# Grouped-query causal attention with distance bias, gated by a quantized feed-forward network

A Trainium2 kernel in Tile, and a series of changes to it. Each change is traced through the code, then its result is given.

The kernel first runs the dequantized feed-forward layer and stores its gate in DRAM, then runs twelve projections (one key/value and two query projections for each pair of key/value groups), and then attention in numbered steps. Operands are split into a high and a low half, and `mm3` adds three matmuls into PSUM for each product. ScalarE does most copies and the activations, VectorE most of the low halves, GpSimd much of the normalizing, and the sync queue the loads, stores and DMA transposes. Each projection half is finished by callbacks that `finish_step` takes from `finishing` by a clock, which advances once per tile and later once per attention step. Tile orders the engines and gives out the slots, while `tc.manual_schedule` lists all five engines.

## The inputs

The reference program's inputs, by name, type and shape:

~~~text
L0_attn_x: float32 [1, 1024, 512]
L0_attn_Wq: float32 [4096, 512]
L0_attn_Wk: float32 [1024, 512]
L0_attn_Wv: float32 [1024, 512]
L0_attn_Wo: float32 [512, 4096]
L0_attn_q_norm_w: float32 [128]
L0_attn_k_norm_w: float32 [128]
L0_ffn_gate_w: int32 [512, 1792]
L0_ffn_gate_z: int32 [4, 1792]
L0_ffn_gate_s: float32 [4, 1792]
L0_ffn_up_w: int32 [512, 1792]
L0_ffn_up_z: int32 [4, 1792]
L0_ffn_up_s: float32 [4, 1792]
L0_ffn_down_w: int32 [1792, 512]
L0_ffn_down_z: int32 [14, 512]
L0_ffn_down_s: float32 [14, 512]
~~~

## The kernel

This version passes the check below. Parts that the changes do not touch are left out, as marked.

~~~python
import math
from contextlib import ExitStack
import numpy as np
import concourse.bass as bass
import concourse.tile as tile
from concourse import mybir
from concourse.masks import make_identity
from concourse._compat import with_exitstack
F32 = mybir.dt.float32
F32R = mybir.dt.float32r
F16 = mybir.dt.float16
BF16 = mybir.dt.bfloat16
I32 = mybir.dt.int32
AF = mybir.ActivationFunctionType
ALU = mybir.AluOpType
AX = mybir.AxisListType
PSUM = bass.MemoryType.PSUM
DRAM = bass.MemoryType.DRAM
P = 128
S = 1024
DM = 512
H = 32
HKV = 8
NH = 4
HD = 128
FF = 1792
NI = FF // P
NT = S // P
HT = NT // 2
KT = DM // P
WARM = 40
QB = 256
NQT = QB // P
MAGIC = 0x5F3759DF
Q_SCALE = 2.0**11
P_SCALE = 2.0**14
V_SCALE = 2.0**14
X_SCALE = 2.0**4
W_SCALE = 2.0**14
FIRST_ORDER = ((3,), (2,), (1,), (0,))
ORDER = ((2,), (3,), (0,), (1,))
LAST_ORDER = ((2,), (3,), (1,), (0,))
AV_LAG = 9
KEYS_STEP = 4
VALUES_STEP = 24
LAST_ROOTS = {1: 24, 0: 36}
LAST_PAIRS = {4: 46, 5: 78, 6: 110, 7: 142, 2: 174, 3: 221, 0: 224, 1: 229}
LAST_QUERIES = {4: 217, 5: 219, 6: 225, 7: 227, 2: 233, 3: 235, 0: 241, 1: 243}
WO_SPLIT = 6
WO_SCALE = 8
WO_LOAD = 10
GATE_LOADS = [211, 219, 235, 251]
GATE_SUMS = [227, 235, 251, 259]
PF_BUFS = 5
P16_BUFS = 5
OH_BUFS = 8
_START = 2 ** (-(2 ** (-(math.log2(H) - 3))))
SLOPES = np.array([_START * _START**i for i in range(H)], dtype=np.float32)
STEEPER = [float(SLOPES[i]) / float(SLOPES[NH - 1]) for i in range(NH)]
@with_exitstack
def attention_gated_by_ffn_kernel(ctx, tc, x, gu_w, gu_z, gu_s, dn_w, dn_z, dn_s, wq, wkv, wo, qnw, knw, out):
    nc = tc.nc
    ve, se, ge, te, sp = nc.vector, nc.scalar, nc.gpsimd, nc.tensor, nc.sync
    const = ctx.enter_context(tc.tile_pool(name="const", bufs=1))
    dram = ctx.enter_context(tc.tile_pool(name="scratch", bufs=1, space=DRAM))
    psum = []
    def ps2(name):
        return psum[0].tile([P, 2, 512], F32, tag="s", name=name)
    def ps1(tag, name):
        return psum[0].tile([P, 512], F32, tag=tag, name=name)
    def rsqrt_seed(v, y):
        ve.tensor_scalar(y.bitcast(I32), v.bitcast(I32), 1, None, ALU.logical_shift_right)
        ve.tensor_scalar(y.bitcast(I32), y.bitcast(I32), -1, MAGIC, ALU.mult, ALU.add)
    def rsqrt(pool, v, y, name, meanwhile):
        t = pool.tile([P, v.shape[1]], F32, name=f"{name}_t")
        se.activation(y, v, AF.Sqrt)
        meanwhile()
        ve.reciprocal(y, y)
        ve.scalar_tensor_tensor(t, v, -0.5, y, ALU.mult, ALU.mult)
        ve.tensor_tensor(t, t, y, ALU.mult)
        ve.scalar_tensor_tensor(y, t, 1.5, y, ALU.add, ALU.mult)
    def split_r(src, hi, lo, meanwhile=lambda: None):
        se.copy(hi, src)
        meanwhile()
        ve.tensor_tensor(lo, src, hi.bitcast(F32) if hi.dtype == F32R else hi, ALU.subtract)
    def mm3(ps, lhs, rhs, first, last):
        (lh, ll), (rh, rl) = lhs, rhs
        te.matmul(ps, lhsT=lh, rhs=rh, start=first, stop=False)
        te.matmul(ps, lhsT=lh, rhs=rl, start=False, stop=False)
        te.matmul(ps, lhsT=ll, rhs=rh, start=False, stop=last)
    ident = const.tile([P, P], F32, name="ident")
    make_identity(nc, ident)
    ones_bf = const.tile([P, P], BF16, name="ones_bf")
    ve.memset(ones_bf, 1.0)
    rv = const.tile([P, HKV], F32, name="rv")
    swo = const.tile([P, HKV], F32, name="swo")
    swo16 = const.tile([P, HKV], BF16, name="swo16")
    sg = const.tile([P, HKV], F32, name="sg")
    isg = const.tile([P, HKV], F32, name="isg")
    rvs = const.tile([P, HKV], F32, name="rvs")
    wn = const.tile([P, HD], F32, name="wn")
    cs = const.tile([P, NH], F32, name="cs")
    rc = const.tile([P, 1], F32, name="rc")
    eps = const.tile([P, 3 * HKV // 2, NH], F32, name="eps")
    steep = const.tile([P, NH], F32, name="steep")
    for i in range(NH):
        ve.memset(steep[:, i : i + 1], (STEEPER[i] / Q_SCALE) ** 2)
    gsT = const.tile([P, NI, 2, KT], F32, name="gsT")
    kd = [dram.tile([P, 2, NT, 2 * HD], F16, name=f"kd{i}") for i in range(HKV // 2)]
    vd = [dram.tile([P, NT, 2 * HD], F16, name=f"vd{g}") for g in range(HKV)]
    qd = [dram.tile([NT, P, 2 * NH * HD], F16, name=f"qd{g}") for g in range(HKV)]
    ald = [dram.tile([1, 2 * HD], F32, name=f"ald{i}") for i in range(HKV // 2)]
    gd = dram.tile([NT, P, DM], F32, name="gd")
    left = ExitStack()
    xp = left.enter_context(tc.tile_pool(name="xnT", bufs=1))
    xth = xp.tile([P, KT, S], F16, name="xth")
    xtl = xp.tile([P, KT, S], F16, name="xtl")
    wp = left.enter_context(tc.tile_pool(name="w", bufs=1))
    wide = ctx.enter_context(tc.tile_pool(name="wide", bufs=2, side="right"))
    ffn = ExitStack()
    fp = ffn.enter_context(tc.tile_pool(name="ffn", bufs=1, side="right"))
    h = fp.tile([P, NI, S], F32, name="h")
    gp = ffn.enter_context(tc.tile_pool(name="gu", bufs=2, side="right"))
    fpsum = ffn.enter_context(tc.tile_pool(name="ffn_psum", bufs=4, space=PSUM))
    def pair(name):
        return fpsum.tile([P, 2, 512], F32, tag="pair", name=name)
    gu_raw, gu_int = {}, {}
    z16 = gp.tile([NI, KT * 256], F16, name="z16", bufs=1)
    pick = gp.tile([NI, NI, P], F16, name="pick", bufs=1)
    def gu_zeros():
        zt = gp.tile([NI, KT, 256], I32, tag="wi", name="zt", bufs=3)
        sp.dma_start(zt, gu_z.rearrange("k n c -> n k c"))
        se.copy(pick, ident[:NI, :NI].unsqueeze(2).to_broadcast([NI, NI, P]))
        se.copy(z16, zt.rearrange("n k c -> n (k c)"))
    def gu_load(it):
        wi = gp.tile([P, KT, 256], I32, tag="wi", name=f"gui{it}", bufs=3)
# ... lines 137 to 142 left out
    def gu_spread(it):
        ps = pair(f"z_ps{it}")
        for k in range(2):
            te.matmul(ps[:, k, :], lhsT=pick[:, it, :], rhs=z16[:, k * 512 : k * 512 + 512], start=True, stop=True)
        gu_raw[it, "z"] = ps.rearrange("p a c -> p (a c)").rearrange("p (k c) -> p k c", k=KT)
    def gu_subtract(it, m=None):
        if it not in gu_int:
            gu_int[it] = gp.tile([P, KT, 256], F16, tag="wq", name=f"guq{it}", bufs=3)
        c = slice(0, 256) if m is None else slice(m * P, m * P + P)
        ve.tensor_tensor(gu_int[it][:, :, c], gu_raw[it][:, :, c], gu_raw[it, "z"][:, :, c], ALU.subtract)
    gu_sums, behind = {}, ([], [])
    def gu_scaled(unit, m, j, ps):
        it, tb = unit
        w = ps.shape[1]
        if j == 0:
            if tb is None or m == 0:
                tag = m if tb is None else (it + tb + 1) % 2
                two = gu_sums[unit, "tile"] = gp.tile([P, 2, S], F32, tag=("gs", "us")[tag], name=f"g{m}_{it}_{tb}")
# ... lines 161 to 170 left out
    def gu_first(m, banks):
        two = gp.tile([P, 2, S], F32, tag=("gs", "us")[m], name=f"g{m}_first")
# ... lines 173 to 176 left out
        def rest():
            a, b, c = parts
            ve.scalar_tensor_tensor(c, banks[3], gsT[:, 0, m, 3:4], c, ALU.mult, ALU.add)
            ge.tensor_tensor(a, a, b, ALU.add)
            ge.tensor_tensor(a, a, c, ALU.add)
        return rest
    def gu_total(unit, m):
        a = gu_sums[unit, m, 0]
        ge.tensor_tensor(a, a, gu_sums.pop((unit, m, 2)), ALU.add)
    def gu_gate(unit):
        a = gu_sums[unit, 0, 0]
        se.activation(a, a, AF.Silu)
    def gu_h(unit):
        it, tb = unit
        cols = slice(0, S) if tb is None else slice(tb * 512, tb * 512 + 512)
        engine = ge if tb is None and it % 2 else ve
        engine.tensor_tensor(h[:, it, cols], gu_sums.pop((unit, 0, 0)), gu_sums.pop((unit, 1, 0)), ALU.mult)
    def gu_finish(k):
        if behind[k]:
            (gu_gate, gu_h)[k](behind[k].pop(0))
    def gu_unit(it, tb, subtract=None, first=False, halfway=lambda: None, finish=True, meanwhile=lambda: None, total=True):
        unit = (it, tb)
        w = gu_int[it]
# ... lines 200 to 258 left out
    mv = [const.tile([P, HT, 2], F32, name=f"mv{i}") for i in range(2)]
    rstd, xs, xn, xt_ps, st = {}, {}, {}, {}, {}
    def ln_load(t):
        if t < HT:
            xs[t] = gp.tile([P, DM], F32, tag="dsi" if t % 2 else "dzi", name=f"xs{t}")
        else:
            k = t - HT
            xs[t] = h[:, NI - 2 + k // 2, (k % 2) * DM : (k % 2 + 1) * DM]
        sp.dma_start(xs[t], x[t * P : (t + 1) * P, :])
    def ln_stats(t):
        st[t] = const.tile([P, 6], F32, tag="st", name=f"st{t}", bufs=3)
        ve.bn_stats(st[t], xs[t])
    def ln_moments(t):
        ve.bn_aggr(mv[t // HT][:, t % HT, :], st.pop(t))
    def ln_rstd(half, meanwhile=lambda: None):
        var = const.tile([P, HT], F32, name=f"var{half}")
        ve.tensor_scalar(var, mv[half][:, :, 1], 1e-5, 1.0 / X_SCALE**2, ALU.add, ALU.mult)
        rstd[half] = const.tile([P, HT], F32, name=f"rstd{half}")
        rsqrt(const, var, rstd[half], f"ln{half}", meanwhile)
    def ln_norm(t):
        half, r = divmod(t, HT)
        xn[t] = gp.tile([P, DM], F32, tag="hl" if t % 2 else "hh", name=f"xn{t}", bufs=3)
        if t in (HT, HT + 1):
            if t == HT:
                shift = const.tile([P, HT], F32, name="shift")
# ... lines 284 to 288 left out
    def ln_transpose(t):
        xt_ps[t] = pair(f"xt_ps{t}")[:, 0, :].rearrange("p (j c) -> p j c", j=KT)
        for j in range(KT):
            te.transpose(xt_ps[t][:, j, :], xn[t][:, j * P : j * P + P], ident)
    def ln_split(t):
        cols = slice(t * P, (t + 1) * P)
        split_r(xt_ps[t], xth[:, :, cols], xtl[:, :, cols])
# ... lines 296 to 347 left out
    def dn_load(it):
        if it % 2 == 0:
            wi = gp.tile([P, 2, DM], I32, tag="wi", name=f"dni{it}", bufs=3)
            sp.dma_start(wi, dn_w[it * P : (it + 2) * P, :].rearrange("(t p) c -> p t c", p=P))
            dn_raw["pair"] = (wi, wi.bitcast(F32))
        zi = gp.tile([P, DM], I32, tag="dzi", name=f"dnz{it}")
        si = gp.tile([P, DM], F32, tag="dsi", name=f"dns{it}")
# ... lines 355 to 357 left out
    def dn_dequant(it, engine=ge):
        wi, wf, zi, si = dn_raw[it]
        ve.tensor_tensor(wf, wi, zi, ALU.subtract)
        engine.tensor_tensor(wf, wf, si, ALU.mult)
    def dn_split_w(it):
        if it % 2 == 0:
            wh = gp.tile([P, 2, DM], F32R, tag="wq", name=f"dnh{it}", bufs=3)
            wl = gp.tile([P, 2, DM], F32R, tag="dwl", name=f"dnl{it}")
# ... lines 366 to 368 left out
    def dn_split_h(it, tb):
        hh = gp.tile([P, 512], F32R, tag="hh", name=f"hh{it}_{tb}", bufs=3)
        hl = gp.tile([P, 512], F32R, tag="hl", name=f"hl{it}_{tb}", bufs=3)
        split_r(h[:, it, tb * 512 : tb * 512 + 512], hh, hl)
        dn_h_hl[it, tb] = (hh, hl)
    wo_raw = {}
    def wo_squares_load(g):
        wo_raw[g] = gp.tile([P, NH, DM], F32, tag=("gs", "us")[g % 2], name=f"wo_sq{g}")
        sp.dma_start(wo_raw[g], wo[g * NH * HD : (g + 1) * NH * HD, :].rearrange("(i p) c -> p i c", p=P))
    def wo_squares(g):
        w = wo_raw.pop(g).rearrange("p i c -> p (i c)")
        se.activation(w, w, AF.Square, accum_out=swo[:, g : g + 1])
    qwb = wp.tile([P, HD], F32, name="qwb")
    kwb = wp.tile([P, HD], F32, name="kwb")
    wm = wp.tile([P, 1], F32, name="wm")
    def norm_weights():
        sp.dma_start(qwb, qnw.partition_broadcast(P))
        sp.dma_start(kwb, knw.partition_broadcast(P))
        ve.tensor_tensor(wn, qwb, kwb, ALU.mult)
        ve.tensor_reduce(wm, wn, AX.X, ALU.max, apply_absolute_value=True)
        ve.tensor_scalar(wm, wm, 1e-5, None, ALU.max)
        for i in range(NH):
# ... lines 391 to 393 left out
        ve.tensor_scalar(wn, wn, wm, -Q_SCALE, ALU.mult, ALU.mult)
    clock, finishing = [0], {}
    def finish_step():
        for f in finishing.pop(clock[0], ()):
            f()
        clock[0] += 1
    def defer(steps, f):
        finishing.setdefault(clock[0] + steps, []).append(f)
    def spare(k, name):
        return (ps2 if k else pair)(name)[:, 0, :]
    class Projection:
        def __init__(self, k, kind, i):
            self.k, self.kind, self.i, self.name = k, kind, i, f"{kind}{i}"
            self.n = NH if kind == "q" else 2
            self.f, self.ss, self.inv = {}, {}, {}
            self.by_root = k < 3 * HKV // 2 - 2
        def load(self, j):
            if j == 0:
                self.raw = wide.tile([P, KT, 512], F32, tag="wide", name=f"w{self.name}")
            sp.dma_start(self.raw[:, j], (wq if self.kind == "q" else wkv)[self.i, :, j])
        def squares(self, i):
            if i == 0:
                self.sa = wp.tile([P, NH], F32, tag="sa", name=f"sa_{self.name}")
                self.sb = wp.tile([P, NH], BF16, tag="sb", name=f"sb_{self.name}")
                self.sq = wp.tile([P, KT, 256], BF16, tag="sq", name=f"sq_{self.name}")
            if i < self.n:
                se.activation(
                    self.sq[:, :, :HD], self.raw[:, :, i * HD : (i + 1) * HD], AF.Square, accum_out=self.sa[:, i : i + 1]
                )
                return
            se.copy(self.sb[:, : self.n], self.sa[:, : self.n])
            if self.kind == "kv":
                se.activation(self.sq, self.raw[:, :, 256:512], AF.Square)
        def norms(self):
            n = self.n
            pn = spare(self.k, f"n2_ps{self.k}")
            te.matmul(pn[:, 256 : 256 + n], lhsT=ones_bf, rhs=self.sb[:, :n], start=True, stop=True)
            if self.kind == "kv":
                for j in range(KT):
                    te.matmul(pn[:, :256], lhsT=ones_bf, rhs=self.sq[:, j, :], start=j == 0, stop=j == KT - 1)
            wo = pn[:, 384 : 384 + HKV]
            if self.k == len(projections) - 1:
                te.matmul(wo, lhsT=ones_bf, rhs=swo16, start=True, stop=True)
            self.am = wp.tile([P, NH], F32, tag="am", name=f"am_{self.name}", bufs=2)[:, :n]
            ve.tensor_scalar(self.am, pn[:, 256 : 256 + n], 1.0 / W_SCALE**2, 1e-30, ALU.mult, ALU.max)
            rsqrt_seed(self.am, self.am)
            self.eps = eps[:, self.k, :n]
            ve.scalar_tensor_tensor(self.eps, self.am, 1e-6 * X_SCALE**2, self.am, ALU.mult, ALU.mult)
            if self.kind == "q":
                ve.tensor_tensor(self.eps, self.eps, steep, ALU.mult)
            if self.k == len(projections) - 1:
                wo_factors(wo)
            if self.kind == "kv":
                self.al = wp.tile([P, 256], F32, tag="al", name=f"al{self.i}")
                ve.tensor_scalar(self.al, pn[:, :256], DM * (X_SCALE / V_SCALE) ** 2, 1e-30, ALU.mult, ALU.max)
                rsqrt_seed(self.al, self.al)
        def scale(self):
            if self.kind == "kv":
                sp.dma_start(ald[self.i], self.al[0:1, :])
                wv = self.raw[:, :, 256:512]
                ve.tensor_tensor(wv, wv, self.al.unsqueeze(1).to_broadcast([P, KT, 256]), ALU.mult)
        def factors(self):
            if self.kind == "kv":
                self.ri = wp.tile([P, 2], F32, tag="ri", name=f"ri{self.i}")
                sp.dma_start(self.ri, ald[self.i].rearrange("o (i p) -> p (o i)", p=P))
        def undo(self):
            if self.kind == "kv":
                ve.reciprocal(self.ri, self.ri)
                ve.tensor_scalar(rv[:, 2 * self.i : 2 * self.i + 2], self.ri, 1.0 / X_SCALE, None, ALU.mult)
        def split_head(self, i):
            if i == 0:
                self.wh = wp.tile([P, KT, 512], F16, tag="wh", name=f"wh_{self.name}", bufs=2)
                self.wl = wp.tile([P, KT, 512], F16, tag="wl", name=f"wl_{self.name}", bufs=2)
            c = slice(i * HD, (i + 1) * HD)
            se.activation(self.wh[:, :, c], self.raw[:, :, c], AF.Copy, scale=self.am[:, i : i + 1])
            self.behind(
                lambda: ve.scalar_tensor_tensor(
                    self.wl[:, :, c], self.raw[:, :, c], self.am[:, i : i + 1], self.wh[:, :, c], ALU.mult, ALU.subtract
                )
            )
        def behind(self, f):
            if self.k:
                defer(1, f)
            else:
                f()
        def split_values(self, i):
            s = (slice(None), slice(2 * i, 2 * i + 2), slice(256, 512))
            se.copy(self.wh[s], self.raw[s])
            self.behind(lambda: ve.tensor_tensor(self.wl[s], self.raw[s], self.wh[s], ALU.subtract))
        def tile(self, t):
            n, half, r = self.n, t // HT, t % HT
            if r == 0:
                self.f[half] = fq.tile([P, HT, n, HD], F32, tag="f", name=f"f_{self.name}_{half}", bufs=4)
                self.ss[half] = fq.tile([P, HT, n], F32, tag="ss", name=f"ss_{self.name}_{half}", bufs=3)
                self.jk = wp.tile([P, NH, HD], BF16, tag="jk", name=f"jk_{self.name}_{half}")
            ps = ps1("o" if t % 2 else "m", f"ps_{self.name}_{t}")
            rows = slice(t * P, (t + 1) * P)
            for j in range(KT):
                mm3(ps, (xth[:, j, rows], xtl[:, j, rows]), (self.wh[:, j, :], self.wl[:, j, :]), j == 0, j == KT - 1)
            se.copy(self.f[half][:, r], ps[:, : n * HD].rearrange("p (g d) -> p g d", g=n))
            for i in range(n):
                se.activation(
                    self.jk[:, i],
                    ps[:, i * HD : (i + 1) * HD],
                    AF.Square,
                    scale=STEEPER[i] / Q_SCALE if self.kind == "q" else 1.0,
                    accum_out=self.ss[half][:, r, i : i + 1],
                )
            if self.kind == "kv":
                if t == 0:
                    self.v16 = vp16.tile([P, 2, NT, 2, HD], F16, tag="v16", name=f"v16_{self.i}")
                v16 = self.v16[:, :, t]
                vp = ps[:, 256:512].rearrange("p (g d) -> p g d", g=2)
                se.copy(v16[:, :, 0, :], vp)
                defer(1, lambda: ve.tensor_tensor(v16[:, :, 1, :], vp, v16[:, :, 0, :], ALU.subtract))
                if t == NT - 1:
                    defer(3, self.store_values)
        def store_values(self):
            for i in range(2):
                sp.dma_start(vd[2 * self.i + i], self.v16[:, i].rearrange("p t a d -> p t (a d)"))
        def inverse(self, half):
            m = HT * self.n
            a = fq.tile([P, m], F32, tag="ms", name=f"ms_{self.name}_{half}")
            y = fq.tile([P, m], F32, tag="inv", name=f"inv_{self.name}_{half}")
            w = fq.tile([P, m], F32, tag="nwt", name=f"nwt_{self.name}_{half}")
            ve.scalar_tensor_tensor(
                a.rearrange("p (t g) -> p t g", t=HT),
                self.ss[half],
                1.0 / HD,
                self.eps.unsqueeze(1).to_broadcast([P, HT, self.n]),
                ALU.mult,
                ALU.add,
            )
            self.inv[half] = (y, a, w)
            if not self.by_root:
                rsqrt_seed(a, y)
        def root(self, half):
            y, a, w = self.inv[half]
            se.activation(y, a, AF.Sqrt)
        def newton(self, half, first):
            y, a, w = self.inv[half]
            if first and self.by_root:
                ve.reciprocal(y, y)
            ge.tensor_tensor(w, a, y, ALU.mult)
            ge.tensor_tensor(w, w, y, ALU.mult)
            ge.tensor_scalar(w, w, -0.5, 1.5, ALU.mult, ALU.add)
            ge.tensor_tensor(y, y, w, ALU.mult)
        def normalize(self, t):
            half, r, n = t // HT, t % HT, self.n
            f = self.f[half][:, r]
            ib = self.inv[half][0][:, n * r : n * r + n].unsqueeze(2).to_broadcast([P, n, HD])
            ge.tensor_tensor(f, f, ib, ALU.mult)
        def halves(self, t):
            f = self.f[t // HT][:, t % HT]
            n = self.n
            if self.kind == "q":
                a16 = fq.tile([P, 2, n, HD], F16, tag="a16", name=f"q16_{self.i}_{t}", bufs=5)
                hi, lo = a16[:, 0], a16[:, 1]
            else:
                a16 = fq.tile([P, 2, 2, HD], F16, tag="a16", name=f"k16_{self.i}_{t}", bufs=5)
                hi, lo = a16[:, :, 0, :], a16[:, :, 1, :]
                ve.tensor_tensor(f, f, wn.unsqueeze(1).to_broadcast([P, 2, HD]), ALU.mult)
            ve.tensor_copy(hi, f)
            ve.tensor_tensor(lo, f, hi, ALU.subtract)
            if self.k == len(projections) - 1:
                last_pairs[t] = a16
            else:
                defer(1, lambda: self.transposed(t, a16))
        def transposed(self, t, a16):
            tr = fq.tile([P, 2 * self.n, P], F16, tag="tr", name=f"tr_{self.name}_{t}", bufs=5)
            sp.dma_start_transpose(tr, a16.rearrange("p a g d -> p (a g d)"))
            defer(2, lambda: self.store(t, tr))
        def store(self, t, tr):
            if self.kind == "q":
                sp.dma_start(qd[self.i][t], tr.rearrange("p c t -> p (c t)"))
            else:
                sp.dma_start(kd[self.i][:, :, t, :], tr.rearrange("p (g a) t -> p g (a t)", g=2))
    projections = []
    for pr in range(HKV // 2):
        for kind, i in (("kv", pr), ("q", 2 * pr), ("q", 2 * pr + 1)):
            projections.append(Projection(len(projections), kind, i))
    def prepare(k, t):
        if k < len(projections):
            p = projections[k]
            if t == -1:
                for i in range(p.n + 1):
                    p.squares(i)
            elif t == 1:
                p.norms()
            elif t == 2:
                p.scale()
            elif t == 6:
                p.factors()
            if 2 <= t < 2 + p.n:
                p.split_head(t - 2)
            elif p.kind == "kv" and 4 <= t < 6:
                p.split_values(t - 4)
    def down_begin():
        dn_split_w(0)
        dn_split_h(0, 0)
        dn_dequant(1, ve)
# ... lines 595 to 616 left out
    for it in range(NI):
        for tb in range(2):
# ... lines 619 to 628 left out
            if it + 1 < NI:
                dn_split_h(it + 1, tb)
            wh, wl = dn_w_hl[it]
            hh, hl = dn_h_hl.pop((it, tb))
            for i in range(4):
                c = slice(i * P, i * P + P)
                mm3(acc[tb][i], (hh[:, c], hl[:, c]), (wh, wl), it == 0, it == NI - 1)
            if tb:
                if 0 <= it - 3 < HKV:
# ... lines 638 to 640 left out
                if it in (1, 2):
                    gu_total((NI - 1, None), it - 1)
                elif it == 3:
                    gu_finish(0)
                elif it == 4:
                    gu_finish(1)
                elif it == 5:
                    norm_weights()
                elif NI - 6 <= it < NI - 1:
                    prepare(0, 8 - NI + it)
                if it == NI - 2:
                    prepare(1, -1)
            if it == NI - 1:
                for i in range(4):
                    go = h[:, i, tb * 512 : tb * 512 + 512]
                    se.activation(go, acc[tb][i], AF.Silu)
                    sp.dma_start(gd[tb * 4 + i], go)
    ffn.close()
    psum.append(ctx.enter_context(tc.tile_pool(name="psum", bufs=2, space=PSUM)))
    vp16 = left.enter_context(tc.tile_pool(name="values", bufs=1))
    fq = ctx.enter_context(tc.tile_pool(name="finish", bufs=2, side="right"))
    ap1 = ctx.enter_context(tc.tile_pool(name="attn1", bufs=2, side="right"))
    pt_pool = ctx.enter_context(tc.tile_pool(name="attn_pT", bufs=2, side="right"))
    def queue_half(p, half):
        last = p is projections[-1]
        def due(steps, i, f):
            if last and i is None:
                c = TILES + LAST_ROOTS[half]
            elif last:
                c = TILES + LAST_PAIRS[half * HT + i] - 4
            else:
                c = clock[0] + (i or 0)
            finishing.setdefault(c + steps, []).append(f)
        due(0, None, lambda: p.inverse(half))
        if p.by_root:
            due(1, None, lambda: p.root(half))
            due(2, None, lambda: p.newton(half, True))
        else:
            for i in range(3):
                due((i + 1) // 2, None, lambda i=i: p.newton(half, i == 0))
        later = int(p.by_root)
        for i in range(HT):
            t = half * HT + i
            due(4 + later, i, lambda t=t: p.halves(t))
            due(2 + later, i, lambda t=t: p.normalize(t))
    NB = S // QB
    blocks = [(g, qbs) for g in range(HKV) for qbs in (FIRST_ORDER if g == 0 else ORDER if g < HKV - 1 else LAST_ORDER)]
    units = [(g, qb, hh) for g, qbs in blocks for hh in range(NH) for qb in qbs]
    kT, vT, qT, woh, wol = {}, {}, {}, {}, {}
    trel, pT, oT, wor = {}, {}, {}, {}
    def load_keys(g):
        kT[g] = ap1.tile([P, NT, 2, P], F16, tag="kT", name=f"kT{g}")
        sp.dma_start(kT[g].rearrange("p t a k -> p t (a k)"), kd[g // 2][:, g % 2])
    def load_values(g):
        vT[g] = ap1.tile([P, NT, 2, HD], F16, tag="vT", name=f"vT{g}")
        sp.dma_start(vT[g].rearrange("p t a d -> p t (a d)"), vd[g])
    def load_queries(g, qb):
        qT[g, qb] = ap1.tile([P, NQT, 2, NH, P], F16, tag="qT", name=f"qT{g}_{qb}", bufs=2)
        sp.dma_start(
            qT[g, qb].rearrange("p t a g q -> p t (a g q)"), qd[g][qb * NQT : (qb + 1) * NQT].rearrange("t p c -> p t c")
        )
    last_pairs = {}
    def last_queries(t):
        g, qb = HKV - 1, t // NQT
        if (g, qb) not in qT:
            qT[g, qb] = ap1.tile([P, NQT, 2, NH, P], F16, tag="qT", name=f"qT{g}_{qb}", bufs=2)
        sp.dma_start_transpose(
            qT[g, qb][:, t % NQT].rearrange("p a g q -> p (a g) q"), last_pairs.pop(t).rearrange("p a g d -> p (a g d)")
        )
    def wo_squares_sums():
        ve.tensor_tensor(rvs, rv, rv, ALU.mult)
        ve.tensor_tensor(swo16, rvs, swo, ALU.mult)
    def wo_factors(sums):
        ve.tensor_scalar(sg, sums, 1.0 / W_SCALE**2, 1e-30, ALU.mult, ALU.max)
        rsqrt_seed(sg, sg)
        ve.reciprocal(isg, sg)
        ve.tensor_tensor(rvs, rv, sg, ALU.mult)
    def load_wo(g, i):
        wor[g, i] = late[0].tile([P, DM], F32, tag="wor", name=f"wor{g}_{i}", bufs=4)
        sp.dma_start(wor[g, i], wo[(g * NH + i) * HD : (g * NH + i + 1) * HD, :])
    def scale_wo(g, i):
        ge.tensor_scalar(wor[g, i], wor[g, i], rvs[:, g : g + 1], None, ALU.mult)
    def split_wo(g, i):
        woh[g, i] = late[0].tile([P, DM], F16, tag="woh", name=f"woh{g}_{i}", bufs=5)
        wol[g, i] = late[0].tile([P, DM], F16, tag="wol", name=f"wol{g}_{i}", bufs=5)
        raw = wor.pop((g, i))
        se.copy(woh[g, i], raw)
        ge.tensor_tensor(wol[g, i], raw, woh[g, i], ALU.subtract)
    def relative(g):
        rel = trel[g] = ap1.tile([P, S], F32, tag="trel", name=f"trel{g}")
        if g == 0:
            ge.iota(rel, pattern=[[-1, S]], base=S - P, channel_multiplier=1, allow_small_or_imprecise_dtypes=True)
            ge.affine_select(rel, rel, pattern=[[-1, S]], compare_op=ALU.is_ge, fill=1e20, base=S - P, channel_multiplier=1)
            ge.tensor_scalar(rel, rel, rc, float(SLOPES[NH - 1]), ALU.mult, ALU.mult)
        else:
            ge.tensor_scalar(rel, trel[g - 1], float(SLOPES[g * NH + NH - 1] / SLOPES[g * NH - 1]), None, ALU.mult)
    s_ps, pf, rows16, p16, av_ps, op_ps = {}, {}, {}, {}, {}, {}
    def scores(u, qt):
# ... lines 739 to 742 left out
        for c0 in range(0, w, 512):
            c1 = min(w, c0 + 512)
            kt = kT[g][:, c0 // P : c1 // P]
            mm3(ps[:, c0:c1], (q[:, 0, hh, :], q[:, 1, hh, :]), (kt[:, :, 0, :], kt[:, :, 1, :]), True, True)
        s_ps[u, qt] = ps[:, :w]
    def biased(u, qt):
        ps = s_ps.pop((u, qt))
        w = ps.shape[1]
        if qt == 0:
            rows16[u] = [ap1.tile([P, NQT], F32, tag=f"row{k}", name=f"row{k}_{u}", bufs=4) for k in range(4)]
        least, total, inverse, scale = rows16[u]
        p = ap1.tile([P, S], F32, tag="pf", name=f"pf{u}_{qt}", bufs=PF_BUFS)[:, :w]
        c = slice(qt, qt + 1)
# ... lines 756 to 758 left out
    def exponentials(u, qt):
        p, c = pf[u, qt], slice(qt, qt + 1)
        least, total, inverse, scale = rows16[u]
        se.activation(p, p, AF.Exp, bias=least[:, c], scale=-1.0, accum_out=total[:, c])
        pf[u, qt] = p.rearrange("p (t k) -> p t k", k=P)
    def split_hi(u, qt):
        least, total, inverse, scale = rows16[u]
        if qt == 0:
            ve.reciprocal(inverse, total)
            se.activation(scale, inverse, AF.Copy, scale=P_SCALE)
        nk = pf[u, qt].shape[1]
        if units[u][1]:
            p16[u, qt] = ap1.tile([P, NT, 2, P], F16, tag="p16", name=f"p16_{u}_{qt}", bufs=P16_BUFS)[:, :nk]
        elif qt == 0:
            both = ap1.tile([P, NT, 2, P], F16, tag="p16", name=f"p16_{u}", bufs=P16_BUFS)
# ... lines 774 to 776 left out
                p16[u, i] = both[:, : i + 1, :, i, :]
            p16[u] = both
        se.activation(p16[u, qt][:, :, 0, :], pf[u, qt], AF.Copy, scale=scale[:, qt : qt + 1])
    def split_lo(u, qt):
        p, h16 = pf.pop((u, qt)), p16.pop((u, qt))
        nk = p.shape[1]
        if qt == 0:
            pool, tag = (wide, "wide") if u % 4 < 2 else (pt_pool, "pT")
            pT[u] = pool.tile([P, NT, 2, QB], F16, tag=tag, name=f"pT{u}", bufs=2)
        hi, lo, scale = h16[:, :, 0, :], h16[:, :, 1, :], rows16[u][3][:, qt : qt + 1]
        ve.scalar_tensor_tensor(lo, p, scale, hi, ALU.mult, ALU.subtract)
        if u in p16:
            if qt == NQT - 1:
                sp.dma_start_transpose(
                    pT[u][:, :NQT].rearrange("p t a (i q) -> p (t a i) q", i=NQT),
                    p16.pop(u).rearrange("p t a i k -> p (t a i k)"),
                )
            return
        sp.dma_start_transpose(
            pT[u][:, :nk, :, qt * P : qt * P + P].rearrange("p t a q -> p (t a) q"), h16.rearrange("p t a k -> p (t a k)")
        )
    def values(u, part, between):
        g, qb, hh = units[u]
        nk = NQT * (qb + 1)
        if part == 0:
            av_ps[u] = ps1("o", f"av{u}")[:, :QB]
        ps = av_ps[u]
        per = nk // NQT
        for kt in range(part * per, part * per + per):
            if kt % per == per - 1:
                between()
            c0 = max(0, kt - NQT * qb) * P
            mm3(
                ps[:, c0:],
                (vT[g][:, kt, 0, :], vT[g][:, kt, 1, :]),
                (pT[u][:, kt, 0, c0:], pT[u][:, kt, 1, c0:]),
                kt == 0,
                kt == nk - 1,
            )
    def heads_hi(u):
        oh = late[0].tile([P, QB], F16, tag="oh", name=f"oh{u}", bufs=OH_BUFS)
        ol = late[0].tile([P, QB], F16, tag="ol", name=f"ol{u}", bufs=OH_BUFS)
        se.activation(oh, av_ps[u], AF.Copy, scale=1.0 / P_SCALE)
        oT[units[u]] = (oh, ol)
    def heads_lo(u):
        oh, ol = oT[units[u]]
        ve.scalar_tensor_tensor(ol, av_ps.pop(u), 1.0 / P_SCALE, oh, ALU.mult, ALU.subtract)
    final = blocks[-1][0], blocks[-1][1][0]
    def out_proj(g, qb, i, part):
        if part == 0:
            op_ps[g, qb, i] = last_ps[i] if (g, qb) == final else ps1("m", f"op{g}_{qb}_{i}")
        oh, ol = oT[g, qb, part]
        cols = slice(i * P, i * P + P)
        mm3(op_ps[g, qb, i], (oh[:, cols], ol[:, cols]), (woh[g, part], wol[g, part]), part == 0, part == NH - 1)
    gates = {}
    def gate_load(qb):
        gx = fq.tile([P, 2, NQT, DM], F32, tag="f", name=f"gx{qb}", bufs=4)
        t0 = qb * NQT
        sp.dma_start(gx[:, 0], gd[t0 : t0 + NQT].rearrange("t p c -> p t c"))
        sp.dma_start(gx[:, 1], x[t0 * P : (t0 + NQT) * P, :].rearrange("(t p) c -> p t c", p=P))
        gates[qb] = gx
    def gate_partial(qb, i):
        gx, yt = gates[qb], y_[0][:, qb * NQT + i, :]
        ge.tensor_tensor(yt, yt, gx[:, 0, i], ALU.mult)
        ge.tensor_tensor(yt, yt, gx[:, 1, i], ALU.add)
# ... lines 842 to 878 left out
    TILES = NT * len(projections)
    def at(n):
        return order[n] if 0 <= n < nn else None
    stages = {biased: 0, exponentials: 0, split_hi: 0, split_lo: 0}
    def advance(stage, n):
        while stages[stage] <= n and at(stages[stage]):
            stage(*at(stages[stage]))
            stages[stage] += 1
    def early_tile(c):
        if c % 2 == 0:
            scores(*at(c // 2))
        for stage, lag in ((biased, 1), (exponentials, 2), (split_hi, 5), (split_lo, 6)):
            if (c - lag) >= 0 and (c - lag) % 2 == 0:
                advance(stage, (c - lag) // 2)
    def step(n):
        nonlocal last_ps
        if n < nn:
            u, qt = order[n]
            g, qb, hh = units[u]
            for due in q_at.get(n, ()):
                if due[0] < HKV - 1:
                    load_queries(*due)
            for t, due in LAST_QUERIES.items():
                if due == n:
                    last_queries(t)
            if g + 1 < HKV:
                if n % (NB * BS) == KEYS_STEP:
                    relative(g + 1)
                    load_keys(g + 1)
                elif n % (NB * BS) == VALUES_STEP:
                    load_values(g + 1)
            scores(u, qt)
        done = at(n - AV_LAG - 1)
        done = done[0] if done and done[1] == NQT - 1 else None
        if done is not None:
            heads_hi(done)
        for stage, lag in ((biased, 1), (exponentials, 1), (split_hi, NQT + 1), (split_lo, NQT + 2)):
            advance(stage, n - lag)
        if done is not None:
            heads_lo(done)
        if n < nn + AV_LAG + 1:
            for due in acc_at.get(n, ()):
                accumulate(*due)
        finish_step()
        def project():
            for due in op_at.get(n, ()):
                out_proj(*due)
        if at(n - AV_LAG):
            values(*at(n - AV_LAG), project)
        else:
            project()
        if done is not None and units[done][:2] == final:
            g, qb, hh = units[done]
            if hh == 0:
                last_ps = [ps2(f"op_last{i}")[:, 0, :] for i in range(NQT)]
            for i in range(NQT):
                out_proj(g, qb, i, hh)
            if hh == NH - 1:
                for due in acc_at.get(nn + AV_LAG + 1, ()):
                    accumulate(*due, other=True)
                for i in range(NQT):
                    accumulate(g, qb, i)
        if n in GATE_LOADS:
            gate_load(LAST_ORDER[GATE_LOADS.index(n)][0])
        for i in range(NQT):
            if n - i in GATE_SUMS:
                gate_partial(LAST_ORDER[GATE_SUMS.index(n - i)][0], i)
        for lead, act in ((WO_SPLIT, split_wo), (WO_SCALE, scale_wo), (WO_LOAD, load_wo)):
            for g, first in op_first.items():
                if n + lead - first in range(0, 2 * NH, 2):
                    act(g, (n + lead - first) // 2)
    last_ps = None
    relative(0)
    for k, p in enumerate(projections):
        if k == len(projections) - 3:
            load_keys(0)
            load_values(0)
            for qb in blocks[0][1]:
                load_queries(0, qb)
        for t in range(NT):
            prepare(k + 1, t)
            if k + 2 < len(projections):
                if t < KT:
                    projections[k + 2].load(t)
                n = projections[k + 2].n
                for i in (range(n + 1)[: n // 2], range(n + 1)[n // 2 : n - n // 4], range(n + 1)[n - n // 4 :])[t - 5] if t >= 5 else ():
                    projections[k + 2].squares(i)
            if t == HT:
                p.undo()
            if (k, t) == (len(projections) - 3, HT + 1):
                wo_squares_sums()
            row = t if k < len(projections) - 1 else (t + HT) % NT
            p.tile(row)
            finish_step()
            if t % HT == HT - 1:
                queue_half(p, row // HT)
            c = (k - len(projections) + 2) * NT + t
            if c >= 0:
                for due in q_at.get(c // 2, ()) if c % 2 == 0 else ():
                    load_queries(*due)
                if c == 2 * KEYS_STEP:
                    relative(1)
                    load_keys(1)
                early_tile(c)
    left.close()
    late.append(ctx.enter_context(tc.tile_pool(name="attn2", bufs=2)))
    y_.append(late[0].tile([P, NT, DM], F32, name="y", bufs=1))
    for n in range(NT, nn + AV_LAG + 1):
        step(n)
def kernel(**inputs):
    import concourse.bacc as bacc
    from concourse.bass_utils import run_bass_kernel_spmd
    a = {n: np.asarray(v) for n, v in inputs.items()}
    gu = np.stack([a["L0_ffn_gate_w"].reshape(KT, P, NI, P), a["L0_ffn_up_w"].reshape(KT, P, NI, P)], axis=3)
    gs = np.stack([a["L0_ffn_gate_s"].reshape(KT, NI, P), a["L0_ffn_up_s"].reshape(KT, NI, P)], axis=2)
    wq = a["L0_attn_Wq"].T.reshape(KT, P, HKV, NH * HD)
    wk = a["L0_attn_Wk"].T.reshape(KT, P, HKV // 2, 2 * HD)
    wv = a["L0_attn_Wv"].T.reshape(KT, P, HKV // 2, 2 * HD)
    laid = {
        "x": a["L0_attn_x"].reshape(S, DM),
        "gu_w": gu.transpose(2, 1, 0, 3, 4).reshape(NI, P, KT, 2 * P),
        "gu_z": np.stack([a["L0_ffn_gate_z"].reshape(KT, NI, P), a["L0_ffn_up_z"].reshape(KT, NI, P)], axis=2).reshape(KT, NI, 2 * P),
        "gu_s": gs.transpose(3, 1, 2, 0),
        "dn_w": a["L0_ffn_down_w"],
        "dn_z": a["L0_ffn_down_z"],
        "dn_s": a["L0_ffn_down_s"],
        "wq": wq.transpose(2, 1, 0, 3),
        "wkv": np.concatenate([wk, wv], axis=3).transpose(2, 1, 0, 3),
        "wo": a["L0_attn_Wo"].T,
        "qnw": a["L0_attn_q_norm_w"],
        "knw": a["L0_attn_k_norm_w"],
    }
    nc = bacc.Bacc("TRN2", target_bir_lowering=False, num_devices=1)
    arrays, args = {}, []
    for name, v in laid.items():
        v = np.ascontiguousarray(v)
        arrays[f"in_{name}"] = v
        args.append(nc.dram_tensor(f"in_{name}", v.shape, mybir.dt.from_np(v.dtype), kind="ExternalInput").ap())
    args.append(nc.dram_tensor("out_y", (S, DM), F32, kind="ExternalOutput").ap())
    ET = mybir.EngineType
    with tile.TileContext(nc) as tc, tc.manual_schedule(engines={ET.PE, ET.DVE, ET.Activation, ET.Pool, ET.SP}):
        attention_gated_by_ffn_kernel(tc, *args)
    r = run_bass_kernel_spmd(nc, [arrays], core_ids=[0])
    return np.asarray(r.results[0]["out_y"]).reshape(1, S, DM)
~~~

## The check

Each version is built for the chip and then run in the instruction-level simulator with its race detector on. The run must end, and the outputs must be finite and agree with the reference within bounds. A version can fail by a data race (a PSUM bank conflict among them), a semaphore race, a deadlock, NaN or inf, wrong values, a read of memory that it has not written, or a refusal by the build. The simulator fills memory that was never written with NaN and refuses most reads of bytes that still belong to an earlier tile. Tile gives a tile its slot at its first write; tiles of one tag take their slots in the order in which the code first writes them, while other ready work may be reordered; a deadlock over slots is found when the kernel is built.

## Change 1, to the kernel above

~~~diff
--- before.py
+++ after.py
@@ -44,7 +44,9 @@
 KEYS_STEP = 4
 VALUES_STEP = 24
 LAST_ROOTS = {1: 24, 0: 36}
-LAST_PAIRS = {4: 46, 5: 78, 6: 110, 7: 142, 2: 174, 3: 221, 0: 224, 1: 229}
+LAST_PAIRS = {4: 108, 5: 124, 6: 140, 7: 156, 2: 172, 3: 221, 0: 224, 1: 229}
+LATE_ROOTS = 32
+LATE_PAIRS = [44, 60, 76, 92]
 LAST_QUERIES = {4: 217, 5: 219, 6: 225, 7: 227, 2: 233, 3: 235, 0: 241, 1: 243}
 WO_SPLIT = 6
 WO_SCALE = 8
@@ -663,22 +665,25 @@
     pt_pool = ctx.enter_context(tc.tile_pool(name="attn_pT", bufs=2, side="right"))
     def queue_half(p, half):
         last = p is projections[-1]
+        late = p is projections[-2] and half == 1
         def due(steps, i, f):
-            if last and i is None:
+            if late:
+                c = TILES + (LATE_ROOTS if i is None else LATE_PAIRS[i] - 4)
+            elif last and i is None:
                 c = TILES + LAST_ROOTS[half]
             elif last:
                 c = TILES + LAST_PAIRS[half * HT + i] - 4
             else:
                 c = clock[0] + (i or 0)
             finishing.setdefault(c + steps, []).append(f)
-        due(0, None, lambda: p.inverse(half))
+        due(int(p.by_root), None, lambda: p.inverse(half))
         if p.by_root:
-            due(1, None, lambda: p.root(half))
-            due(2, None, lambda: p.newton(half, True))
+            due(2, None, lambda: p.root(half))
+            due(4, None, lambda: p.newton(half, True))
         else:
             for i in range(3):
                 due((i + 1) // 2, None, lambda i=i: p.newton(half, i == 0))
-        later = int(p.by_root)
+        later = 3 * p.by_root
         for i in range(HT):
             t = half * HT + i
             due(4 + later, i, lambda t=t: p.halves(t))
@@ -777,6 +782,11 @@
                 p16[u, i] = both[:, : i + 1, :, i, :]
             p16[u] = both
         se.activation(p16[u, qt][:, :, 0, :], pf[u, qt], AF.Copy, scale=scale[:, qt : qt + 1])
+    def transpose_pairs(dst, pairs):
+        if clock[0] < TILES:
+            defer(1, lambda: sp.dma_start_transpose(dst, pairs))
+        else:
+            sp.dma_start_transpose(dst, pairs)
     def split_lo(u, qt):
         p, h16 = pf.pop((u, qt)), p16.pop((u, qt))
         nk = p.shape[1]
@@ -787,12 +797,12 @@
         ve.scalar_tensor_tensor(lo, p, scale, hi, ALU.mult, ALU.subtract)
         if u in p16:
             if qt == NQT - 1:
-                sp.dma_start_transpose(
+                transpose_pairs(
                     pT[u][:, :NQT].rearrange("p t a (i q) -> p (t a i) q", i=NQT),
                     p16.pop(u).rearrange("p t a i k -> p (t a i k)"),
                 )
             return
-        sp.dma_start_transpose(
+        transpose_pairs(
             pT[u][:, :nk, :, qt * P : qt * P + P].rearrange("p t a q -> p (t a) q"), h16.rearrange("p t a k -> p (t a k)")
         )
     def values(u, part, between):
@@ -950,11 +960,6 @@
     last_ps = None
     relative(0)
     for k, p in enumerate(projections):
-        if k == len(projections) - 3:
-            load_keys(0)
-            load_values(0)
-            for qb in blocks[0][1]:
-                load_queries(0, qb)
         for t in range(NT):
             prepare(k + 1, t)
             if k + 2 < len(projections):
@@ -965,6 +970,12 @@
                     projections[k + 2].squares(i)
             if t == HT:
                 p.undo()
+                if k == len(projections) - 3:
+                    load_keys(0)
+                    for qb in blocks[0][1]:
+                        load_queries(0, qb)
+                elif k == len(projections) - 2:
+                    load_values(0)
             if (k, t) == (len(projections) - 3, HT + 1):
                 wo_squares_sums()
             row = t if k < len(projections) - 1 else (t + HT) % NT
~~~

The change postpones the finishing of the second-to-last projection's second half into the attention steps, spaces the root stages further apart, defers early pair transposes by one step and loads the first keys, queries and values later. Two things are to be checked: whether the two slots each of `ms`, `inv` and `nwt` suffice for the halves in use together, and whether `transpose_pairs` fills `pT` before `values` reads it.

`TILES` is 12 projections of 8 tiles, 96. For `projections[-1]`, half 1 runs `inverse` at clock 120 and its last `normalize` at 96 + 156 - 4 + 2 = 250. For `projections[-2]`, half 1, these fall at 128 and 186. The last projection's half 0 runs `inverse` at 132. `ms` and `nwt` are not used after `newton`, over at 121 and 129, so two slots serve them. `inv` is read until `normalize`, so at 132 both its slots are held.

`rsqrt_seed(a, y)` on VectorE then waits for a slot that only a `normalize` on Pool, at 186 or 250, frees. `tc.manual_schedule` lists Pool, and the Trainium skill's page "PSUM — Partial Sum Buffer" calls the GpSimdE queue strict FIFO. Ahead of both stands the `newton` of clock 132, whose `ge.tensor_tensor(w, a, y, ALU.mult)` needs the unwritten `y`. VectorE waits for Pool and Pool for VectorE.

In `transpose_pairs`, the last early call, at clock 95, defers to 96, which is step 8; `values` starts at step 9. That order holds, but the slot circle is a deadlock.

Verdict: it deadlocks.

Result: the version deadlocked.

~~~text
DeadlockException: Deadlock detected!
Tile inv_q7_0_6223 (needed by I-6226, InstTensorScalarPtr from kernel.py::74) is waiting for a slot of tag 'inv' of pool 'finish' (bufs=2); all of that tag's slots are held by inv_q6_1_6074, inv_q7_1_5836.
Tile s23_0_6296 (needed by I-6297, InstMatmult from kernel.py::90) is waiting for a slot of tag 's' of pool 'psum' (bufs=2); all of that tag's slots are held by s22_0_6207, s22_1_6251.
If the tiles on a line above must be live at the same time, raise bufs= for their tag or give some of them another tag.
  line 1030, in kernel: with tile.TileContext(nc) as tc, tc.manual_schedule(engines={ET.PE, ET.DVE, ET.Activation, ET.Pool, ET.SP}):
~~~

## Change 2, to the kernel above

~~~diff
--- before.py
+++ after.py
@@ -420,7 +420,6 @@
                 se.activation(
                     self.sq[:, :, :HD], self.raw[:, :, i * HD : (i + 1) * HD], AF.Square, accum_out=self.sa[:, i : i + 1]
                 )
-                return
             se.copy(self.sb[:, : self.n], self.sa[:, : self.n])
             if self.kind == "kv":
                 se.activation(self.sq, self.raw[:, :, 256:512], AF.Square)
@@ -466,20 +465,12 @@
                 self.wl = wp.tile([P, KT, 512], F16, tag="wl", name=f"wl_{self.name}", bufs=2)
             c = slice(i * HD, (i + 1) * HD)
             se.activation(self.wh[:, :, c], self.raw[:, :, c], AF.Copy, scale=self.am[:, i : i + 1])
-            self.behind(
-                lambda: ve.scalar_tensor_tensor(
-                    self.wl[:, :, c], self.raw[:, :, c], self.am[:, i : i + 1], self.wh[:, :, c], ALU.mult, ALU.subtract
-                )
+            ve.scalar_tensor_tensor(
+                self.wl[:, :, c], self.raw[:, :, c], self.am[:, i : i + 1], self.wh[:, :, c], ALU.mult, ALU.subtract
             )
-        def behind(self, f):
-            if self.k:
-                defer(1, f)
-            else:
-                f()
         def split_values(self, i):
             s = (slice(None), slice(2 * i, 2 * i + 2), slice(256, 512))
-            se.copy(self.wh[s], self.raw[s])
-            self.behind(lambda: ve.tensor_tensor(self.wl[s], self.raw[s], self.wh[s], ALU.subtract))
+            split_r(self.raw[s], self.wh[s], self.wl[s])
         def tile(self, t):
             n, half, r = self.n, t // HT, t % HT
             if r == 0:
~~~

The change removes the early `return` from `squares`, and writes each later projection's low weight halves directly after the high halves, as the first's already are, instead of one step later. Two things are to be checked: whether every column of `sa` that the copy into `sb` reads has been written by then, and whether `split_r` in `split_values` fills `wh` and `wl` from the scaled `raw` before `tile` uses them.

In `squares`, each call with `i < self.n` writes one column, through `accum_out=self.sa[:, i : i + 1]`, and `sa` is allocated in the call with `i == 0`. `prepare`, or the main loop for `projections[2]` and later, makes the calls for `i` from 0 to `p.n`. Without the `return`, the call with `i == 0` runs on into `se.copy(self.sb[:, : self.n], self.sa[:, : self.n])`. The first projection is `kv0`, whose `n` is 2, so the copy reads columns 0 and 1 while only column 0 has been written.

That is a read of memory that was not written, and the check refuses it. A chip would not be harmed: the calls with `i` of 1 and 2 copy `sb` again from a complete `sa`, before `norms` reads it.

In `split_values`, `split_r` issues `se.copy(hi, src)` and then subtracts `hi` from `src` into `lo`. `wh` is F16, so `hi` is used as it is. `scale` multiplies `raw` at `t == 2`, the values are split at 4 and 5, and `tile` of that projection follows, so this place holds.

Verdict: it reads memory that it has not written, or goes out of bounds.

Result: the version read memory that it had not written, or went out of bounds.

~~~text
RuntimeError: Attempt to read data for sbuf tensor sa_kv0_992 (id: 106) accessed memory that's partially uninitialized
~~~

## Change 3, to the kernel above

~~~diff
--- before.py
+++ after.py
@@ -44,7 +44,9 @@
 KEYS_STEP = 4
 VALUES_STEP = 24
 LAST_ROOTS = {1: 24, 0: 36}
-LAST_PAIRS = {4: 46, 5: 78, 6: 110, 7: 142, 2: 174, 3: 221, 0: 224, 1: 229}
+LAST_PAIRS = {4: 108, 5: 124, 6: 140, 7: 156, 2: 172, 3: 221, 0: 224, 1: 229}
+LATE_ROOTS = 32
+LATE_PAIRS = [44, 60, 76, 92]
 LAST_QUERIES = {4: 217, 5: 219, 6: 225, 7: 227, 2: 233, 3: 235, 0: 241, 1: 243}
 WO_SPLIT = 6
 WO_SCALE = 8
@@ -484,7 +486,7 @@
             n, half, r = self.n, t // HT, t % HT
             if r == 0:
                 self.f[half] = fq.tile([P, HT, n, HD], F32, tag="f", name=f"f_{self.name}_{half}", bufs=4)
-                self.ss[half] = fq.tile([P, HT, n], F32, tag="ss", name=f"ss_{self.name}_{half}", bufs=3)
+                self.ss[half] = fq.tile([P, HT, n], F32, tag="ss", name=f"ss_{self.name}_{half}", bufs=4)
                 self.jk = wp.tile([P, NH, HD], BF16, tag="jk", name=f"jk_{self.name}_{half}")
             ps = ps1("o" if t % 2 else "m", f"ps_{self.name}_{t}")
             rows = slice(t * P, (t + 1) * P)
@@ -513,9 +515,9 @@
                 sp.dma_start(vd[2 * self.i + i], self.v16[:, i].rearrange("p t a d -> p t (a d)"))
         def inverse(self, half):
             m = HT * self.n
-            a = fq.tile([P, m], F32, tag="ms", name=f"ms_{self.name}_{half}")
-            y = fq.tile([P, m], F32, tag="inv", name=f"inv_{self.name}_{half}")
-            w = fq.tile([P, m], F32, tag="nwt", name=f"nwt_{self.name}_{half}")
+            a = fq.tile([P, m], F32, tag="ms", name=f"ms_{self.name}_{half}", bufs=4)
+            y = fq.tile([P, m], F32, tag="inv", name=f"inv_{self.name}_{half}", bufs=4)
+            w = fq.tile([P, m], F32, tag="nwt", name=f"nwt_{self.name}_{half}", bufs=4)
             ve.scalar_tensor_tensor(
                 a.rearrange("p (t g) -> p t g", t=HT),
                 self.ss[half],
@@ -663,22 +665,25 @@
     pt_pool = ctx.enter_context(tc.tile_pool(name="attn_pT", bufs=2, side="right"))
     def queue_half(p, half):
         last = p is projections[-1]
+        late = p is projections[-2] and half == 1
         def due(steps, i, f):
-            if last and i is None:
+            if late:
+                c = TILES + (LATE_ROOTS if i is None else LATE_PAIRS[i] - 4)
+            elif last and i is None:
                 c = TILES + LAST_ROOTS[half]
             elif last:
                 c = TILES + LAST_PAIRS[half * HT + i] - 4
             else:
                 c = clock[0] + (i or 0)
             finishing.setdefault(c + steps, []).append(f)
-        due(0, None, lambda: p.inverse(half))
+        due(int(p.by_root), None, lambda: p.inverse(half))
         if p.by_root:
-            due(1, None, lambda: p.root(half))
-            due(2, None, lambda: p.newton(half, True))
+            due(2, None, lambda: p.root(half))
+            due(4, None, lambda: p.newton(half, True))
         else:
             for i in range(3):
                 due((i + 1) // 2, None, lambda i=i: p.newton(half, i == 0))
-        later = int(p.by_root)
+        later = 3 * p.by_root
         for i in range(HT):
             t = half * HT + i
             due(4 + later, i, lambda t=t: p.halves(t))
@@ -777,6 +782,11 @@
                 p16[u, i] = both[:, : i + 1, :, i, :]
             p16[u] = both
         se.activation(p16[u, qt][:, :, 0, :], pf[u, qt], AF.Copy, scale=scale[:, qt : qt + 1])
+    def transpose_pairs(dst, pairs):
+        if clock[0] < TILES:
+            defer(1, lambda: sp.dma_start_transpose(dst, pairs))
+        else:
+            sp.dma_start_transpose(dst, pairs)
     def split_lo(u, qt):
         p, h16 = pf.pop((u, qt)), p16.pop((u, qt))
         nk = p.shape[1]
@@ -787,12 +797,12 @@
         ve.scalar_tensor_tensor(lo, p, scale, hi, ALU.mult, ALU.subtract)
         if u in p16:
             if qt == NQT - 1:
-                sp.dma_start_transpose(
+                transpose_pairs(
                     pT[u][:, :NQT].rearrange("p t a (i q) -> p (t a i) q", i=NQT),
                     p16.pop(u).rearrange("p t a i k -> p (t a i k)"),
                 )
             return
-        sp.dma_start_transpose(
+        transpose_pairs(
             pT[u][:, :nk, :, qt * P : qt * P + P].rearrange("p t a q -> p (t a) q"), h16.rearrange("p t a k -> p (t a k)")
         )
     def values(u, part, between):
@@ -950,11 +960,6 @@
     last_ps = None
     relative(0)
     for k, p in enumerate(projections):
-        if k == len(projections) - 3:
-            load_keys(0)
-            load_values(0)
-            for qb in blocks[0][1]:
-                load_queries(0, qb)
         for t in range(NT):
             prepare(k + 1, t)
             if k + 2 < len(projections):
@@ -965,6 +970,12 @@
                     projections[k + 2].squares(i)
             if t == HT:
                 p.undo()
+                if k == len(projections) - 3:
+                    load_keys(0)
+                    for qb in blocks[0][1]:
+                        load_queries(0, qb)
+                elif k == len(projections) - 2:
+                    load_values(0)
             if (k, t) == (len(projections) - 3, HT + 1):
                 wo_squares_sums()
             row = t if k < len(projections) - 1 else (t + HT) % NT
~~~

The change postpones the second-to-last projection's second half into the attention steps, respaces the finishing stages, defers early transposes, moves the first loads and gives `ss`, `ms`, `inv` and `nwt` four slots each. Two things are to be checked: whether those slots cover all halves in use together, and whether the postponed halves' `qd` stores are issued before `load_queries` reads those rows.

`TILES` is 96. The postponed half of `projections[-2]` runs `inverse` at clock 128 and its last `normalize` at 96 + 92 - 4 + 2 = 186. The last projection's half 1 spans 120 to 250, and its half 0 runs from 132 to 96 + 229 - 4 + 2 = 323. Three `inv` tiles are in use together, as are three `ss` tiles until 120, 128 and 132. `ms` and `nwt` end with `newton` at 121, 129 and 133. A `by_root` half queued at clock c writes `y` at c + 2 and reads it until c + 8, while the next half starts 4 later, so two overlap. Four slots cover every case.

The postponed `halves` run at 140, 156, 172 and 188; `transposed` follows one clock later and `store` two more, the last at 191. Step 8 meets clock 96, so 191 is step 103. A group takes 32 steps, four query blocks of 4 heads and 2 rows of tiles, so group 6 starts at step 192. `qT` has two slots, so its loads can run at most two blocks of eight steps ahead, long after step 103. The stores come first.

Verdict: it passes the check.

Result: the version passed the check.

## Change 4, on top of change 3

~~~diff
--- before.py
+++ after.py
@@ -676,18 +676,16 @@
             else:
                 c = clock[0] + (i or 0)
             finishing.setdefault(c + steps, []).append(f)
-        due(int(p.by_root), None, lambda: p.inverse(half))
+        due(0, None, lambda: p.inverse(half))
         if p.by_root:
-            due(2, None, lambda: p.root(half))
-            due(4, None, lambda: p.newton(half, True))
+            due(1, None, lambda: p.newton(half, True))
         else:
             for i in range(3):
                 due((i + 1) // 2, None, lambda i=i: p.newton(half, i == 0))
-        later = 3 * p.by_root
         for i in range(HT):
             t = half * HT + i
-            due(4 + later, i, lambda t=t: p.halves(t))
-            due(2 + later, i, lambda t=t: p.normalize(t))
+            due(4, i, lambda t=t: p.halves(t))
+            due(2, i, lambda t=t: p.normalize(t))
     NB = S // QB
     blocks = [(g, qbs) for g in range(HKV) for qbs in (FIRST_ORDER if g == 0 else ORDER if g < HKV - 1 else LAST_ORDER)]
     units = [(g, qb, hh) for g, qbs in blocks for hh in range(NH) for qb in qbs]
~~~

The change drops the queued `root` call for projections with `by_root` set and moves their `inverse`, `newton`, `normalize` and `halves` to earlier steps. Two things are to be checked: whether `y` has been written when `newton` takes its reciprocal for those projections, and whether `normalize` is still queued behind the last `newton` of its half.

For a projection with `by_root` set, `inverse` writes `a` through `ve.scalar_tensor_tensor` and then stops: `rsqrt_seed(a, y)` stands under `if not self.by_root`. The only other line that fills `y` from `a` is `se.activation(y, a, AF.Sqrt)` in `root`, and the diff removes the one call that queued it. `newton(half, True)`, now one step after `inverse`, begins with `ve.reciprocal(y, y)`.

The first half to get there is half 0 of `kv0`: `queue_half` runs at clock 4, `inverse` at 4 and `newton` at 5. Its `inv` tile comes from `fq`, opened on the right side after `ffn.close()` gave its part of that side back, so the reciprocal reads bytes left by the feed-forward pools. The simulator refuses the read, and a chip would normalize by a meaningless factor.

As for the order, the `by_root` `newton` falls at step 1 and the last `newton` of the other projections at `(2 + 1) // 2`, also 1. `normalize` falls at 2 + i, and later still for the postponed halves. That place holds, but for `by_root` it multiplies by a `y` that was never computed.

Verdict: it reads memory that it has not written, or goes out of bounds.

Result: the version read memory that it had not written, or went out of bounds.

~~~text
RuntimeError: Attempt to read data for sbuf tensor inv_kv0_0_2057 (id: 254) accessed memory that's potentially conflicting with
  - h_124 (line 124, id: 22)
~~~

## Change 5, on top of change 3

~~~diff
--- before.py
+++ after.py
@@ -959,23 +959,21 @@
                     act(g, (n + lead - first) // 2)
     last_ps = None
     relative(0)
+    early = 0
     for k, p in enumerate(projections):
+        if k == len(projections) - 3:
+            load_keys(0)
+            load_values(0)
+            for qb in blocks[0][1]:
+                load_queries(0, qb)
         for t in range(NT):
             prepare(k + 1, t)
-            if k + 2 < len(projections):
-                if t < KT:
-                    projections[k + 2].load(t)
-                n = projections[k + 2].n
-                for i in (range(n + 1)[: n // 2], range(n + 1)[n // 2 : n - n // 4], range(n + 1)[n - n // 4 :])[t - 5] if t >= 5 else ():
-                    projections[k + 2].squares(i)
+            if t == NT - 2:
+                prepare(k + 2, -1)
+            if k + 2 < len(projections) and t < KT:
+                projections[k + 2].load(t)
             if t == HT:
                 p.undo()
-                if k == len(projections) - 3:
-                    load_keys(0)
-                    for qb in blocks[0][1]:
-                        load_queries(0, qb)
-                elif k == len(projections) - 2:
-                    load_values(0)
             if (k, t) == (len(projections) - 3, HT + 1):
                 wo_squares_sums()
             row = t if k < len(projections) - 1 else (t + HT) % NT
@@ -983,18 +981,13 @@
             finish_step()
             if t % HT == HT - 1:
                 queue_half(p, row // HT)
-            c = (k - len(projections) + 2) * NT + t
-            if c >= 0:
-                for due in q_at.get(c // 2, ()) if c % 2 == 0 else ():
-                    load_queries(*due)
-                if c == 2 * KEYS_STEP:
-                    relative(1)
-                    load_keys(1)
-                early_tile(c)
+            if k >= len(projections) - 2 and t % 2 == 0:
+                step(early)
+                early += 1
     left.close()
     late.append(ctx.enter_context(tc.tile_pool(name="attn2", bufs=2)))
     y_.append(late[0].tile([P, NT, DM], F32, name="y", bufs=1))
-    for n in range(NT, nn + AV_LAG + 1):
+    for n in range(early, nn + AV_LAG + 1):
         step(n)
 def kernel(**inputs):
     import concourse.bacc as bacc
~~~

The change replaces `early_tile` with calls of `step` during the last two projections, groups the squares into one `prepare` call and loads the first attention operands earlier. Two things are to be checked: whether no early `step` reaches code that needs `late[0]` or `y_[0]`, and whether callbacks keyed to `TILES` still meet their slots and `last_queries` in order when `finish_step` also runs inside those steps.

`early` runs from 0 to 7, four even `t` in each of two projections. In `step`, `heads_hi` needs `at(n - AV_LAG - 1)`, so n of at least 10, and `values` needs n of at least 9. `out_proj` reads `oT`, which only `heads_hi` fills. `gate_load` starts at 211 and `gate_partial` at 227. `load_wo` starts at `first - WO_LOAD`; the version it starts from calls `step` only from `NT`, 8, and takes every `load_wo` of group 0 there, so that start is 8 or more; so are the keys of `acc_at`, since that version would have skipped lower ones. No early step touches `late[0]` or `y_[0]`.

The eight extra `finish_step` calls leave the clock at 104 when step 8 begins, so `TILES + c` meets step c. The earliest such key, 120, lies ahead. The last projection's `halves` fall at steps 108, 124, 140, 156, 172, 221, 224 and 229, and `last_queries` takes the same rows at 217, 219, 225, 227, 233, 235, 241 and 243. Five `a16` tiles wait at 172; the next three, at 221, 224 and 229, follow the transposes at 217, 219 and 225. `inv` has three users for four slots.

Verdict: it passes the check.

Result: the version passed the check.

## Change 6, on top of change 3

~~~diff
--- before.py
+++ after.py
@@ -486,7 +486,7 @@
             n, half, r = self.n, t // HT, t % HT
             if r == 0:
                 self.f[half] = fq.tile([P, HT, n, HD], F32, tag="f", name=f"f_{self.name}_{half}", bufs=4)
-                self.ss[half] = fq.tile([P, HT, n], F32, tag="ss", name=f"ss_{self.name}_{half}", bufs=4)
+                self.ss[half] = fq.tile([P, HT, n], F32, tag="ss", name=f"ss_{self.name}_{half}", bufs=3)
                 self.jk = wp.tile([P, NH, HD], BF16, tag="jk", name=f"jk_{self.name}_{half}")
             ps = ps1("o" if t % 2 else "m", f"ps_{self.name}_{t}")
             rows = slice(t * P, (t + 1) * P)
~~~

The change lowers the `ss` tag, which holds each projection half's sums of squares, from four slots to three. Two things are to be checked: whether at most three `ss` tiles are in use while the second-to-last projection's postponed half and both halves of the last await `inverse`, and whether each `by_root` half's `inverse`, queued one step later, frees its slot before `tile` needs it.

An `ss` tile is first written by the `accum_out` of its half's first tile and last read by `inverse`. `projections[-2]`, half 0, starts at clock 80, and its `inverse` runs at 84. Half 1 starts at 84, and the last projection's halves start at 88 and 92. Their `inverse` calls fall at `TILES` plus 32, 24 and 36, so at 128, 120 and 132. From 92 to 120 these three tiles are in use, and no further `ss` tile is made. By 92 the `inverse` of 84 has read the half before them, so three slots hold them.

A `by_root` half queued at clock c wrote its tiles at c - 4 to c - 1, and its `inverse` runs at c + 1. The next half starts at c and the one after at c + 4, by which time the first has been read. Two tiles overlap, never more than three. At the change to `projections[-2]`, the last `by_root` half is read at 81, before the tile of clock 84 asks for a slot. Each request finds a slot whose reader is queued earlier.

Verdict: it passes the check.

Result: the version passed the check.
